# A change to a kernel

A Trainium2 kernel in Tile for eight cores. Each change is traced through the code before it is run; then its result is given, and at the end why.

## The reference

~~~python
import numpy as np
import jax
import jax.numpy as jnp
def _softmax(x, axis=-1):
    return jax.nn.softmax(x, axis=axis)
def _gelu(x):
    return jax.nn.gelu(x, approximate=True)
def _silu(x):
    return jax.nn.silu(x)
def _sigmoid(x):
    return jax.nn.sigmoid(x)
def _layernorm(x, axis=-1, eps=1e-05):
    m = jnp.mean(x, axis=axis, keepdims=True)
    v = jnp.var(x, axis=axis, keepdims=True)
    return (x - m) / jnp.sqrt(v + eps)
def _scatter_add(tgt, idx, src, axis=0):
    return tgt.at[idx].add(src)
def _segment_sum(src, seg, n):
    return jax.ops.segment_sum(src, seg, n)
kernel_name = 'mk_xattn_seq_d1_seqx_r2_1ab7d9'
def setup_float32(seed: int=0):
    np.random.seed(seed)
    _w = jnp.asarray
    def _rec_inputs():
        import jax
        import jax.numpy as jnp
        _rk = jax.random.key(0)
        x = -0.000125 + 0.9999 * jax.random.normal(jax.random.fold_in(_rk, 1), (4, 1024, 1024), jnp.float32)
        _lenS = 1024 - jax.random.randint(jax.random.fold_in(_rk, 7), (4,), 0, max(1, 1024 // 4) + 1, jnp.int32)
        _lenS2 = 2048 - jax.random.randint(jax.random.fold_in(_rk, 8), (4,), 0, max(1, 2048 // 4) + 1, jnp.int32)
        _ctx_1024P = jax.random.normal(jax.random.fold_in(_rk, 11), (4, 16, 512), jnp.float32)
        _ctx_1024c = jax.random.dirichlet(jax.random.fold_in(_rk, 511), 0.3 * jnp.ones((16,), jnp.float32), (4, 2048))
        _ctx_1024t = jnp.einsum('bsk,bkd->bsd', _ctx_1024c, _ctx_1024P)
        _ctx_1024t = _ctx_1024t * jax.lax.rsqrt(jnp.mean(jnp.square(_ctx_1024t)) + 1e-12) * 0.953939
        ctx_1024 = 4.13588e-05 + 0.999923 * (_ctx_1024t + 0.3 * jax.random.normal(jax.random.fold_in(_rk, 611), (4, 2048, 512), jnp.float32))
        return (x, ctx_1024)
    x, ctx_1024 = _rec_inputs()
    def _L0_xattn_setup():
        import jax, jax.numpy as jnp
        import numpy as np
        EPS = 1e-06
        def _rmsnorm(x, w):
            var = jnp.mean(jnp.square(x), axis=-1, keepdims=True)
            return x * jax.lax.rsqrt(var + EPS) * w
        key = jax.random.key(0)
        ks = jax.random.split(key, 6)
        B, N, M = (4, 2048, 1024)
        d_model, memory_dim = (1024, 512)
        hidden_states = jax.random.normal(ks[0], (B, N, d_model), dtype=jnp.float32)
        memory = jax.random.normal(ks[1], (B, M, memory_dim), dtype=jnp.float32)
        W_mem = jax.random.normal(ks[2], (d_model, memory_dim), dtype=jnp.float32) / np.sqrt(memory_dim)
        W_gate = jax.random.normal(ks[3], (d_model, 2 * d_model), dtype=jnp.float32) / np.sqrt(2 * d_model)
        b_gate = jax.random.normal(ks[4], (d_model,), dtype=jnp.float32) * 0.01
        norm_w = jnp.ones((d_model,), dtype=jnp.float32)
        return {'hidden_states': hidden_states, 'memory': memory, 'W_mem': W_mem, 'W_gate': W_gate, 'b_gate': b_gate, 'norm_w': norm_w}
    _L0_xattn_all = _L0_xattn_setup()
    _L0_xattn_in = {k: v for k, v in _L0_xattn_all.items() if k in ('W_mem', 'W_gate', 'b_gate', 'norm_w')}
    del _L0_xattn_all
    return {'x': x, 'ctx_1024': ctx_1024, 'L0_xattn_W_mem': _L0_xattn_in['W_mem'], 'L0_xattn_W_gate': _L0_xattn_in['W_gate'], 'L0_xattn_b_gate': _L0_xattn_in['b_gate'], 'L0_xattn_norm_w': _L0_xattn_in['norm_w']}
def reference_float32(x, ctx_1024, L0_xattn_W_mem, L0_xattn_W_gate, L0_xattn_b_gate, L0_xattn_norm_w):
    import jax
    import jax.numpy as jnp
    def _L0_xattn_ref(hidden_states, memory, W_mem, W_gate, b_gate, norm_w):
        import jax, jax.numpy as jnp
        import numpy as np
        EPS = 1e-06
        def _rmsnorm(x, w):
            var = jnp.mean(jnp.square(x), axis=-1, keepdims=True)
            return x * jax.lax.rsqrt(var + EPS) * w
        D = hidden_states.shape[-1]
        memory_proj = jnp.einsum('bme,de->bmd', memory, W_mem)
        scores = jnp.einsum('bnd,bmd->bnm', hidden_states, memory_proj) / jnp.sqrt(jnp.float32(D))
        attn = jax.nn.softmax(scores, axis=-1)
        memory_context = jnp.einsum('bnm,bmd->bnd', attn, memory_proj)
        gate_input = jnp.concatenate([hidden_states, memory_context], axis=-1)
        gate = jax.nn.sigmoid(jnp.einsum('bnf,df->bnd', gate_input, W_gate) + b_gate)
        fused = hidden_states + gate * memory_context
        return _rmsnorm(fused, norm_w)
    x = _L0_xattn_ref(x, ctx_1024, L0_xattn_W_mem, L0_xattn_W_gate, L0_xattn_b_gate, L0_xattn_norm_w)
    return x
_drawn_inputs = setup_float32
def setup_float32(seed=0):
    import zlib
    import numpy as np
    out = dict(_drawn_inputs(seed))
    spreads = {'L0_xattn_norm_w': (1.0, 0.2)}
    factors = {'L0_xattn_b_gate': 50.71}
    for name, (base, spread) in spreads.items():
        noise = np.random.default_rng([zlib.crc32(name.encode()), seed]).standard_normal(out[name].shape)
        drawn = base * np.exp(spread * noise) if base else spread * noise
        out[name] = jnp.asarray(drawn.astype(out[name].dtype))
    for name, factor in factors.items():
        out[name] = (out[name] * factor).astype(out[name].dtype)
    return out
def setup_inputs():
    return {k: jnp.asarray(v).astype(jnp.bfloat16) for k, v in setup_float32(0).items()}
def reference(**inputs):
    out = reference_float32(**{k: v.astype(jnp.float32) for k, v in inputs.items()})
    return jax.tree.map(lambda v: v.astype(jnp.bfloat16), out)
~~~

## The kernel

This version passes the check below.

~~~python
import contextlib
import itertools
import concourse.bass as bass
from concourse import mybir
from concourse.libnrt import PhysicalAddress, get_dma_mask_from_physical, logical_to_physical_core_id
BF = mybir.dt.bfloat16
F32 = mybir.dt.float32
ACT = mybir.ActivationFunctionType
ALU = mybir.AluOpType
AX = mybir.AxisListType
ENG = mybir.EngineType
def input_shard_spec():
    return {
        "x": (("core_a", "core_b"), "hbm", None),
        "ctx_1024": (("core_a", "core_b"), None, None),
    }
def kernel(tc, ins, outs):
    nc = tc.nc
    x, ctx = ins["x"], ins["ctx_1024"]
    wm, wg = ins["L0_xattn_W_mem"], ins["L0_xattn_W_gate"]
    bg, nw = ins["L0_xattn_b_gate"], ins["L0_xattn_norm_w"]
    out = outs[0]
    groups = [list(range(8))]
    with contextlib.ExitStack() as es:
        es.enter_context(nc.allow_non_contiguous_dma(reason="row broadcast"))
        big = es.enter_context(tc.tile_pool(name="big", bufs=1))
        work = es.enter_context(tc.tile_pool(name="work", bufs=2))
        small = es.enter_context(tc.tile_pool(name="small", bufs=4))
        ps = es.enter_context(tc.tile_pool(name="ps", bufs=3, space=bass.MemoryType.PSUM))
        es.enter_context(tc.manual_schedule(engines={ENG.PE, ENG.SP, ENG.Pool, ENG.DVE, ENG.Activation}))
        warm = big.tile([128, 512], BF, name="warm")
        nc.vector.memset(warm[:], 0.0)
        wps = ps.tile([128, 512], F32, name="wps", tag="t", bufs=2)
        for i in range(7):
            nc.tensor.matmul(wps[:], lhsT=warm[:, :128], rhs=warm[:], start=True, stop=True)
        mhalf = big.tile([128, 1], F32, name="mhalf")
        nc.gpsimd.memset(mhalf[:], -0.5)
        Wm = big.tile([128, 8, 512], BF, name="Wm")
        XT = big.tile([128, 8, 512], BF, name="XT")
        cT = big.tile([128, 4, 2048], BF, name="cT", tag="A")
        cN = big.tile([128, 16, 512], BF, name="cN")
        WmT = big.tile([128, 4, 1024], BF, name="WmT")
        WgT = big.tile([128, 8, 1024], BF, name="WgT")
        WsT = big.tile([128, 8, 128], BF, name="WsT")
        xN = big.tile([128, 4, 1024], BF, name="xN")
        nwb = big.tile([128, 1024], BF, name="nwb")
        bgb = big.tile([128, 1024], BF, name="bgb")
        Gm = big.tile([128, 4, 128], BF, name="Gm")
        GT = big.tile([128, 8, 4, 128], BF, name="GT")
        QT = big.tile([128, 4, 512], BF, name="QT")
        Pall = big.tile([128, 4, 2048], BF, name="Pall", tag="B")
        P = [Pall[:, i, :] for i in range(4)]
        PT = [big.tile([128, 16, 256], BF, name=f"PT{i}") for i in range(2)]
        CT = [big.tile([128, 4, 256], BF, name=f"CT{i}") for i in range(2)]
        wmr = wm.rearrange("(k p) e -> p k e", p=128)
        for a, b in ((0, 1), (1, 2), (2, 4), (4, 6), (6, 8)):
            nc.scalar.dma_start(out=Wm[:, a:b, :], in_=wmr[:, a:b, :])
            nc.sync.dma_start_transpose(out=XT[:, a:b, :], in_=x[0, :, 128 * a:128 * b])
        for c in range(4):
            nc.sync.dma_start_transpose(out=cT[:, :, 512 * c:512 * c + 512], in_=ctx[0, 512 * c:512 * c + 512, :])
        cr = ctx[0].rearrange("(t p) e -> p t e", p=128)
        for i in range(2):
            nc.sync.dma_start(out=cN[:, 8 * i:8 * i + 8, :], in_=cr[:, 8 * i:8 * i + 8, :])
        pid = nc.sync.partition_id()
        nc.sync.dma_start_transpose(out=WsT[:], in_=wg[bass.ds(pid * 128, 128), 1024:2048])
        outv = out[:, :, :].flatten().rearrange("(r q p d) -> q p r d", r=8, q=4, p=128)
        qps = [ps.tile([128, 512], F32, name=f"q{e}", tag="s" if e < 3 else "g", bufs=3) for e in range(4)]
        for k in range(8):
            for e in range(4):
                nc.tensor.matmul(qps[e][:], lhsT=Wm[:, k, 128 * e:128 * e + 128], rhs=XT[:, k, :],
                                 start=(k == 0), stop=(k == 7))
        for e in range(4):
            if e % 2:
                nc.scalar.activation(out=QT[:, e, :], in_=qps[e][:], func=ACT.Copy, scale=1.0 / 32)
            else:
                nc.vector.tensor_scalar(out=QT[:, e, :], in0=qps[e][:], scalar1=1.0 / 32, scalar2=None, op0=ALU.mult)
        nm = [small.tile([128, 4], F32, name=f"nm{i}", bufs=1) for i in range(4)]
        sm = [small.tile([128, 4], F32, name=f"sm{i}", bufs=1) for i in range(4)]
        fac = [small.tile([128, 4], F32, name=f"fac{i}", bufs=1) for i in range(4)]
        turn = itertools.count()
        def scores(qt, c):
            s = ps.tile([128, 512], F32, name="s", tag="sg"[next(turn) % 2], bufs=3)
            for e in range(4):
                nc.tensor.matmul(s[:], lhsT=QT[:, e, 128 * qt:128 * qt + 128], rhs=cT[:, e, 512 * c:512 * c + 512],
                                 start=(e == 0), stop=(e == 3))
            nc.vector.tensor_reduce(out=nm[qt][:, c:c + 1], in_=s[:], axis=AX.X, op=ALU.max, negate=True)
            if c == 3:
                gm = small.tile([128, 1], F32, name="gm")
                nc.vector.tensor_reduce(out=gm[:], in_=nm[qt][:], axis=AX.X, op=ALU.min)
                nc.scalar.activation(out=fac[qt][:], in_=nm[qt][:], func=ACT.Exp, bias=gm[:], scale=-1.0)
            nc.scalar.activation(out=P[qt][:, 512 * c:512 * c + 512], in_=s[:], func=ACT.Exp,
                                 bias=nm[qt][:, c:c + 1], scale=1.0, accum_out=sm[qt][:, c:c + 1])
        def row_factor(qt):
            tt = small.tile([128, 4], F32, name="tt")
            nc.vector.tensor_tensor(out=tt[:], in0=fac[qt][:], in1=sm[qt][:], op=ALU.mult)
            tot = small.tile([128, 1], F32, name="tot")
            nc.vector.tensor_reduce(out=tot[:], in_=tt[:], axis=AX.X, op=ALU.add)
            rec = small.tile([128, 1], F32, name="rec")
            nc.vector.reciprocal(rec[:], tot[:])
            nc.vector.tensor_scalar(out=fac[qt][:], in0=fac[qt][:], scalar1=rec[:], scalar2=None, op0=ALU.mult)
            p = P[qt]
            for c in (0, 1, 2):
                sl = slice(512 * c, 512 * c + 512)
                nc.vector.tensor_scalar(out=p[:, sl], in0=p[:, sl], scalar1=fac[qt][:, c:c + 1], scalar2=None, op0=ALU.mult)
            nc.scalar.activation(out=p[:, 1536:2048], in_=p[:, 1536:2048], func=ACT.Copy, scale=fac[qt][:, 3:4])
        def transpose_p(qt):
            nc.sync.dma_start_transpose(out=PT[qt // 2][:, :, (qt % 2) * 128:(qt % 2) * 128 + 128], in_=P[qt])
        def load_wgt(a, b):
            nc.sync.dma_start_transpose(out=WgT[:, :, a:b], in_=wg[a:b, 0:1024])
        def context(h):
            for eb in range(4):
                cp = ps.tile([128, 256], F32, name="cp", tag="t", bufs=2)
                for m in range(16):
                    nc.tensor.matmul(cp[:], lhsT=cN[:, m, 128 * eb:128 * eb + 128], rhs=PT[h][:, m, :],
                                     start=(m == 0), stop=(m == 15))
                if eb % 2:
                    nc.scalar.copy(out=CT[h][:, eb, :], in_=cp[:])
                else:
                    nc.vector.tensor_copy(out=CT[h][:, eb, :], in_=cp[:])
        for qt, c in ((0, 0), (1, 0), (0, 1), (1, 1), (0, 2), (0, 3), (1, 2)):
            scores(qt, c)
        row_factor(0)
        transpose_p(0)
        scores(1, 3)
        scores(2, 0)
        row_factor(1)
        transpose_p(1)
        nc.sync.dma_start_transpose(out=WmT[:], in_=wm[:, :])
        for qt, c in ((2, 1), (2, 2), (2, 3), (3, 0)):
            scores(qt, c)
        row_factor(2)
        transpose_p(2)
        load_wgt(0, 256)
        for c in (1, 2, 3):
            scores(3, c)
        row_factor(3)
        transpose_p(3)
        load_wgt(256, 512)
        load_wgt(512, 1024)
        nc.sync.dma_start(out=nwb[:], in_=nw[None, :].to_broadcast([128, 1024]))
        nc.sync.dma_start(out=bgb[:], in_=bg[None, :].to_broadcast([128, 1024]))
        gp = ps.tile([128, 4, 128], F32, name="gp", tag="g", bufs=3)
        for e in range(4):
            for k in range(8):
                nc.tensor.matmul(gp[:, e, :], lhsT=Wm[:, k, 128 * e:128 * e + 128], rhs=WsT[:, k, :],
                                 start=(k == 0), stop=(k == 7))
        nc.vector.tensor_copy(out=Gm[:], in_=gp[:])
        context(0)
        O = [big.tile([128, 8, 1024], BF, name=f"O{i}", tag=t) for i, t in enumerate(["A", "B", "C", "D"])]
        with tc.collective(replica_groups=groups, shared_outs=[GT[:]] + [o[:] for o in O], sems=29) as cc:
            inc = cc.remote_dma_broadcast_einops(GT[:], Gm[:], remote_sem=cc.sems[0], repeat="R p e f -> S p R e f")
            cc.wait_inc(cc.sems[0], inc, acquire=[GT[:]])
            nc.gpsimd.dma_start(out=xN[:], in_=x[0].rearrange("(t p) e -> p t e", p=128))
            context(1)
            senders = (1, 3, 5, 4, 7, 2, 6)
            def mm_x(qt, sl, lg):
                for k in range(8):
                    nc.tensor.matmul(lg[:], lhsT=XT[:, k, 128 * qt:128 * qt + 128], rhs=WgT[:, k, sl],
                                     start=(k == 0), stop=False)
            def mm_c(qt, sl, lg):
                h, o = qt // 2, (qt % 2) * 128
                for eb in range(4):
                    nc.tensor.matmul(lg[:], lhsT=CT[h][:, eb, o:o + 128], rhs=GT[:, sl.start // 128:sl.stop // 128, eb, :],
                                     start=False, stop=(eb == 3))
            def mm_m(qt, sl, mc):
                h, o = qt // 2, (qt % 2) * 128
                for eb in range(4):
                    nc.tensor.matmul(mc[:], lhsT=CT[h][:, eb, o:o + 128], rhs=WmT[:, eb, sl],
                                     start=(eb == 0), stop=(eb == 3))
            def gates(qt, splits):
                n = len(splits)
                g = work.tile([128, 1024], F32, name="g")
                ss = small.tile([128, n], F32, name="ss")
                v = small.tile([128, 1], F32, name="v")
                pre = small.tile([128, 1], F32, name="pre")
                sls = [slice(sum(splits[:i]), sum(splits[:i + 1])) for i in range(n)]
                lgs, mcs, th, u, f = {}, {}, {}, {}, {}
                def psum(i):
                    lgs[i] = ps.tile([128, splits[i]], F32, name="lg", tag="s", bufs=3)
                    mcs[i] = ps.tile([128, splits[i]], F32, name="mc", tag="g", bufs=3)
                def front(i):
                    lb = work.tile([128, splits[i]], F32, name="lb")
                    nc.vector.tensor_tensor(out=lb[:], in0=lgs[i][:], in1=bgb[:, sls[i]], op=ALU.add)
                    th[i] = work.tile([128, splits[i]], F32, name="th")
                    nc.scalar.activation(out=th[i][:], in_=lb[:], func=ACT.Tanh, scale=0.5)
                def mix(i):
                    u[i] = work.tile([128, splits[i]], F32, name="u")
                    nc.vector.scalar_tensor_tensor(out=u[i][:], in0=th[i][:], scalar=1.0, in1=mcs[i][:], op0=ALU.add, op1=ALU.mult)
                def residual(i):
                    f[i] = work.tile([128, splits[i]], F32, name="f")
                    nc.vector.scalar_tensor_tensor(out=f[i][:], in0=u[i][:], scalar=0.5, in1=xN[:, qt, sls[i]], op0=ALU.mult, op1=ALU.add)
                def square(i):
                    sq = work.tile([128, splits[i]], BF, name="sq")
                    nc.scalar.activation(out=sq[:], in_=f[i][:], func=ACT.Square, scale=1.0 / 32, accum_out=ss[:, i:i + 1])
                    (nc.vector if i == n - 1 else nc.gpsimd).tensor_tensor(out=g[:, sls[i]], in0=f[i][:], in1=nwb[:, sls[i]], op=ALU.mult)
                def presum(i):
                    if i == 0:
                        nc.vector.tensor_scalar(out=pre[:], in0=ss[:, 0:1], scalar1=1e-6, scalar2=None, op0=ALU.add)
                    else:
                        nc.vector.tensor_tensor(out=pre[:], in0=pre[:], in1=ss[:, i:i + 1], op=ALU.add)
                for i in range(n):
                    psum(i)
                    mm_x(qt, sls[i], lgs[i])
                    if qt or i:
                        mm_c(qt, sls[i], lgs[i])
                        mm_m(qt, sls[i], mcs[i])
                    else:
                        mm_m(qt, sls[i], mcs[i])
                        mm_c(qt, sls[i], lgs[i])
                front(0)
                mix(0)
                residual(0)
                square(0)
                front(1)
                mix(1)
                presum(0)
                if n == 3:
                    front(2)
                    residual(1)
                    square(1)
                    mix(2)
                    residual(2)
                    square(2)
                    presum(1)
                else:
                    residual(1)
                    square(1)
                nc.vector.scalar_tensor_tensor(out=v[:], in0=ss[:, n - 1:n], scalar=1.0, in1=pre[:], op0=ALU.mult, op1=ALU.add)
                rs = small.tile([128, 1], F32, name="rs")
                nc.gpsimd.tensor_tensor(out=rs[:], in0=v[:], in1=mhalf[:], op=ALU.pow)
                y = work.tile([128, 1024], BF, name="y")
                nc.vector.tensor_scalar(out=y[:, 0:640], in0=g[:, 0:640], scalar1=rs[:], scalar2=None, op0=ALU.mult)
                nc.scalar.activation(out=y[:, 640:1024], in_=g[:, 640:1024], func=ACT.Copy, scale=rs[:])
                sem = cc.sems[1 + 7 * qt:8 + 7 * qt]
                for arm in tc.SwitchCoreId([ENG.Pool], n=256):
                    rank = arm.logical % 8
                    ph = logical_to_physical_core_id(arm.logical - rank, arm.node_id_4, trn_type="TRN2")
                    pa = PhysicalAddress.from_phys(ph)
                    if rank:
                        cc.remote_dma(O[qt][:, rank, :], y[:], remote_sem=sem[rank - 1], pid=pa.pnc, routing_id=pa.rid,
                                      dma_engine_mask=get_dma_mask_from_physical(arm.pa.phys, ph))
                    else:
                        for r in senders:
                            mask = get_dma_mask_from_physical(
                                logical_to_physical_core_id(arm.logical + r, arm.node_id_4, trn_type="TRN2"), ph)
                            cc.wait_inc(sem[r - 1], mask.bit_count(), acquire=[O[qt][:, r, :]])
                nc.sync.dma_start(out=outv[qt][:, 0, :], in_=y[:], cond=(pid == 0))
                for r in senders:
                    nc.sync.dma_start(out=outv[qt][:, r, :], in_=O[qt][:, r, :], cond=(pid == 0))
            for qt in range(3):
                gates(qt, [512, 512])
            gates(3, [512, 384, 128])
~~~

## The check

Each version is built for the chip and then run in the instruction-level simulator with its race detector on. The run must end, and the outputs must be finite and agree with the reference within bounds. A version can fail by a data race, a semaphore race, a deadlock, NaN or inf, wrong values, a read of memory that it has not written, or a refusal by the build. The simulator fills memory that was never written with NaN and refuses most reads of bytes that still belong to an earlier tile. Tile gives a tile its slot at its first write; tiles of one tag take their slots in the order in which the code first writes them, while other ready work may be reordered; a deadlock over slots is found when the kernel is built. The race detector takes semaphore waits and drains, with what follows from them, as order. Queue order serves between TensorE's matmuls and transposes, except in the row-tile case below; on another engine it does not order a compute instruction's write after an earlier compute instruction's read, whatever the distance. It also counts as data races, when nothing orders them, two engines on one PSUM bank and 32-partition quadrant, reads included; two matmuls from different row tiles of one tiling mode into one bank and quadrant; and two Pool instructions in which different Q7 cores both read or both write the same 16 partitions, the cores being counted from each operand's start partition. A wait on an engine's compute instruction covers its earlier compute instructions. Most reads of SBUF or PSUM bytes last written under another tensor's name are refused, padding included.

## Change 1, to the kernel above

~~~diff
--- before.py
+++ after.py
@@ -35,6 +35,8 @@
             nc.tensor.matmul(wps[:], lhsT=warm[:, :128], rhs=warm[:], start=True, stop=True)
         mhalf = big.tile([128, 1], F32, name="mhalf")
         nc.gpsimd.memset(mhalf[:], -0.5)
+        one = big.tile([1, 128], BF, name="one")
+        nc.gpsimd.memset(one[:], 1.0)
         Wm = big.tile([128, 8, 512], BF, name="Wm")
         XT = big.tile([128, 8, 512], BF, name="XT")
         cT = big.tile([128, 4, 2048], BF, name="cT", tag="A")
@@ -146,13 +148,25 @@
                                  start=(k == 0), stop=(k == 7))
         nc.vector.tensor_copy(out=Gm[:], in_=gp[:])
         context(0)
-        O = [big.tile([128, 8, 1024], BF, name=f"O{i}", tag=t) for i, t in enumerate(["A", "B", "C", "D"])]
-        with tc.collective(replica_groups=groups, shared_outs=[GT[:]] + [o[:] for o in O], sems=29) as cc:
+        O = [big.tile([128, 8, 1024 if i < 3 else 1026], BF, name=f"O{i}", tag=t) for i, t in enumerate(["A", "B", "C", "D"])]
+        GH = big.tile([128, 4, 512], BF, name="GH")
+        nc.gpsimd.memset(GH[:], 0.0)
+        nc.gpsimd.memset(O[3][:], 0.0)
+        apid = nc.scalar.partition_id()
+        with tc.collective(replica_groups=groups, shared_outs=[GT[:], GH[:]] + [o[:] for o in O], sems=33) as cc:
             inc = cc.remote_dma_broadcast_einops(GT[:], Gm[:], remote_sem=cc.sems[0], repeat="R p e f -> S p R e f")
             cc.wait_inc(cc.sems[0], inc, acquire=[GT[:]])
             nc.gpsimd.dma_start(out=xN[:], in_=x[0].rearrange("(t p) e -> p t e", p=128))
             context(1)
-            senders = (1, 3, 5, 4, 7, 2, 6)
+            senders = (1, 2, 4, 5, 6, 3, 7)
+            early = (2, 6, 3, 7)
+            def arms():
+                for arm in tc.SwitchCoreId([ENG.Pool], n=256):
+                    rank = arm.logical % 8
+                    phys = [logical_to_physical_core_id(arm.logical - rank + r, arm.node_id_4, trn_type="TRN2") for r in range(8)]
+                    pa = PhysicalAddress.from_phys(phys[0])
+                    masks = [get_dma_mask_from_physical(p, phys[0]) if r else 0 for r, p in enumerate(phys)]
+                    yield rank, dict(pid=pa.pnc, routing_id=pa.rid, dma_engine_mask=masks[rank]), masks
             def mm_x(qt, sl, lg):
                 for k in range(8):
                     nc.tensor.matmul(lg[:], lhsT=XT[:, k, 128 * qt:128 * qt + 128], rhs=WgT[:, k, sl],
@@ -169,9 +183,10 @@
                                      start=(eb == 0), stop=(eb == 3))
             def gates(qt, splits):
                 n = len(splits)
+                last = n == 3
                 g = work.tile([128, 1024], F32, name="g")
+                gh = work.tile([128, 512], BF, name="gh", bufs=1)
                 ss = small.tile([128, n], F32, name="ss")
-                v = small.tile([128, 1], F32, name="v")
                 pre = small.tile([128, 1], F32, name="pre")
                 sls = [slice(sum(splits[:i]), sum(splits[:i + 1])) for i in range(n)]
                 lgs, mcs, th, u, f = {}, {}, {}, {}, {}
@@ -179,6 +194,10 @@
                     lgs[i] = ps.tile([128, splits[i]], F32, name="lg", tag="s", bufs=3)
                     mcs[i] = ps.tile([128, splits[i]], F32, name="mc", tag="g", bufs=3)
                 def front(i):
+                    if i == 2:
+                        th[i] = work.tile([128, splits[i]], F32, name="th")
+                        nc.scalar.activation(out=th[i][:], in_=lgs[i][:], func=ACT.Tanh, scale=0.5)
+                        return
                     lb = work.tile([128, splits[i]], F32, name="lb")
                     nc.vector.tensor_tensor(out=lb[:], in0=lgs[i][:], in1=bgb[:, sls[i]], op=ALU.add)
                     th[i] = work.tile([128, splits[i]], F32, name="th")
@@ -192,7 +211,8 @@
                 def square(i):
                     sq = work.tile([128, splits[i]], BF, name="sq")
                     nc.scalar.activation(out=sq[:], in_=f[i][:], func=ACT.Square, scale=1.0 / 32, accum_out=ss[:, i:i + 1])
-                    (nc.vector if i == n - 1 else nc.gpsimd).tensor_tensor(out=g[:, sls[i]], in0=f[i][:], in1=nwb[:, sls[i]], op=ALU.mult)
+                    dst = gh[:] if last and i == 0 else g[:, sls[i]]
+                    (nc.vector if i == n - 1 else nc.gpsimd).tensor_tensor(out=dst, in0=f[i][:], in1=nwb[:, sls[i]], op=ALU.mult)
                 def presum(i):
                     if i == 0:
                         nc.vector.tensor_scalar(out=pre[:], in0=ss[:, 0:1], scalar1=1e-6, scalar2=None, op0=ALU.add)
@@ -201,6 +221,8 @@
                 for i in range(n):
                     psum(i)
                     mm_x(qt, sls[i], lgs[i])
+                    if i == 2:
+                        nc.tensor.matmul(lgs[i][:], lhsT=one[:], rhs=bgb[0:1, sls[i]], start=False, stop=False)
                     if qt or i:
                         mm_c(qt, sls[i], lgs[i])
                         mm_m(qt, sls[i], mcs[i])
@@ -211,6 +233,13 @@
                 mix(0)
                 residual(0)
                 square(0)
+                if last:
+                    for rank, kw, masks in arms():
+                        if rank in early:
+                            cc.remote_dma(GH[:, early.index(rank), :], gh[:], remote_sem=cc.sems[29 + early.index(rank)], **kw)
+                        if rank == 0:
+                            for i, r in enumerate(early):
+                                cc.wait_inc(cc.sems[29 + i], masks[r].bit_count(), acquire=[GH[:, i, :]])
                 front(1)
                 mix(1)
                 presum(0)
@@ -225,28 +254,39 @@
                 else:
                     residual(1)
                     square(1)
-                nc.vector.scalar_tensor_tensor(out=v[:], in0=ss[:, n - 1:n], scalar=1.0, in1=pre[:], op0=ALU.mult, op1=ALU.add)
-                rs = small.tile([128, 1], F32, name="rs")
-                nc.gpsimd.tensor_tensor(out=rs[:], in0=v[:], in1=mhalf[:], op=ALU.pow)
-                y = work.tile([128, 1024], BF, name="y")
-                nc.vector.tensor_scalar(out=y[:, 0:640], in0=g[:, 0:640], scalar1=rs[:], scalar2=None, op0=ALU.mult)
-                nc.scalar.activation(out=y[:, 640:1024], in_=g[:, 640:1024], func=ACT.Copy, scale=rs[:])
+                y = work.tile([128, 1026], BF, name="y")
+                rs = y[:, 1024:1026].bitcast(F32)
+                nc.vector.tensor_tensor(out=pre[:], in0=ss[:, n - 1:n], in1=pre[:], op=ALU.add)
+                nc.gpsimd.tensor_tensor(out=rs, in0=pre[:], in1=mhalf[:], op=ALU.pow)
+                if last:
+                    nc.vector.tensor_scalar(out=y[:, 0:512], in0=gh[:], scalar1=rs, scalar2=None, op0=ALU.mult)
+                    nc.vector.tensor_scalar(out=y[:, 512:768], in0=g[:, 512:768], scalar1=rs, scalar2=None, op0=ALU.mult)
+                    nc.scalar.activation(out=y[:, 768:1024], in_=g[:, 768:1024], func=ACT.Copy, scale=rs)
+                else:
+                    nc.vector.tensor_scalar(out=y[:, 0:640], in0=g[:, 0:640], scalar1=rs, scalar2=None, op0=ALU.mult)
+                    nc.scalar.activation(out=y[:, 640:1024], in_=g[:, 640:1024], func=ACT.Copy, scale=rs)
                 sem = cc.sems[1 + 7 * qt:8 + 7 * qt]
-                for arm in tc.SwitchCoreId([ENG.Pool], n=256):
-                    rank = arm.logical % 8
-                    ph = logical_to_physical_core_id(arm.logical - rank, arm.node_id_4, trn_type="TRN2")
-                    pa = PhysicalAddress.from_phys(ph)
-                    if rank:
-                        cc.remote_dma(O[qt][:, rank, :], y[:], remote_sem=sem[rank - 1], pid=pa.pnc, routing_id=pa.rid,
-                                      dma_engine_mask=get_dma_mask_from_physical(arm.pa.phys, ph))
+                for rank, kw, masks in arms():
+                    if rank and last and rank in early:
+                        cc.remote_dma(O[qt][:, rank, 512:1026].bitcast(F32), y[:, 512:1026].bitcast(F32), remote_sem=sem[rank - 1], **kw)
+                    elif rank:
+                        cc.remote_dma(O[qt][:, rank, 0:1024], y[:, 0:1024], remote_sem=sem[rank - 1], **kw)
                     else:
                         for r in senders:
-                            mask = get_dma_mask_from_physical(
-                                logical_to_physical_core_id(arm.logical + r, arm.node_id_4, trn_type="TRN2"), ph)
-                            cc.wait_inc(sem[r - 1], mask.bit_count(), acquire=[O[qt][:, r, :]])
-                nc.sync.dma_start(out=outv[qt][:, 0, :], in_=y[:], cond=(pid == 0))
-                for r in senders:
-                    nc.sync.dma_start(out=outv[qt][:, r, :], in_=O[qt][:, r, :], cond=(pid == 0))
+                            part = slice(512, 1026) if last and r in early else slice(0, 1024)
+                            cc.wait_inc(sem[r - 1], masks[r].bit_count(), acquire=[O[qt][:, r, part]])
+                if last:
+                    nc.scalar.dma_start(out=outv[qt][:, 0, :], in_=y[:, 0:1024], cond=(apid == 0))
+                    for r in senders:
+                        if r in early:
+                            nc.vector.tensor_scalar(out=O[qt][:, r, 0:512], in0=GH[:, early.index(r), :],
+                                                    scalar1=O[qt][:, r, 1024:1026].bitcast(F32), scalar2=None, op0=ALU.mult)
+                            nc.sync.dma_start(out=outv[qt][:, r, :], in_=O[qt][:, r, 0:1024], cond=(pid == 0))
+                        else:
+                            nc.scalar.dma_start(out=outv[qt][:, r, :], in_=O[qt][:, r, 0:1024], cond=(apid == 0))
+                else:
+                    for r in (0,) + senders:
+                        nc.sync.dma_start(out=outv[qt][:, r, :], in_=O[qt][:, r, 0:1024] if r else y[:, 0:1024], cond=(pid == 0))
             for qt in range(3):
                 gates(qt, [512, 512])
             gates(3, [512, 384, 128])
~~~

### Trace

1. Hunks in order.
- Setup: new `one` [1,128] BF, set to 1.0 by Pool.
- Before the collective: `O[3]` becomes 1026 wide, `GH` [128,4,512] is added, both are zeroed by Pool; `apid` is read on ACT; `shared_outs` gains `GH`; sems go from 29 to 33.
- `senders` is reordered; `early` and the generator `arms()` are new.
- `gates`: `last`, `gh` (bufs=1); `v` removed.
- `front(2)`: tanh straight from PSUM; the bias now comes from a K=1 matmul.
- `square(0)` of the last gate writes `gh`; an early send follows it.
- Tail: `rs` lives in `y[:,1024:1026]`; `y` scaling is split differently; early ranks send columns 512:1026; core 0 rebuilds 0:512; output DMAs of the last gate are split over SP and ACT.

2. Space. The `big` pool in bytes per partition: warm 1024, mhalf 4, Wm 8192, XT 8192, A 16384, cN 16384, WmT 8192, WgT 16384, WsT 2048, xN 8192, nwb and bgb 4096, Gm 1024, GT 8192, QT 4096, B 16384, PT 16384, CT 4096, C 16384, D 8*1026*2 = 16416, GH 4096, one 256. Sum 176420. The `work` pool: g 8192, lb, th, u, f 16384, sq 2048, y 4104, gh 1024, sum 31752. The `small` pool: 192 + 4*44 = 368. Total 208540. Rounding each row to 32 bytes adds 28 + 56 + 784, giving 209408. The Trainium skill's SBUF page gives about 208 KiB usable, 212992 bytes. It fits with about 3.5 KB left. PSUM tags are unchanged: t 2, s 3, g 3, eight banks.

3. Semaphores. `sem = cc.sems[1 + 7 * qt:8 + 7 * qt]` at qt=3 covers 22..28. The early ones are `cc.sems[29 + early.index(rank)]`, 29..32, so 33 is exact. Rank 2 raises 29, rank 6 raises 30, rank 3 raises 31, rank 7 raises 32; core 0 waits `cc.sems[29 + i]` with `r` in the same order. The count is `masks[r].bit_count()`, and the sender's mask is `masks[rank]` from the same `phys` list, so both sides agree. `phys[rank]` is the physical id of `arm.logical`, which stands for the former `arm.pa.phys`. No semaphore has two senders.

4. Early switch: can it block for ever? Core 0's Pool stops there until ranks 2, 6, 3 and 7 have sent `gh`. Their `gh` needs `f[0]`, which needs GT and local data. Core 0 has already issued its GT broadcast earlier in its Pool order. No later act of core 0 is needed by the senders. The waits only run toward core 0. Ranks 1, 4 and 5 and the unused cases emit nothing in this switch, so their arms are empty; how the builder treats an empty arm is not printed.

5. `GH` and `O[3]` on cores other than 0. The rebuild `tensor_scalar(out=O[qt][:, r, 0:512], in0=GH[...], scalar1=O[qt][:, r, 1024:1026]...)` has no condition, so seven cores run it without receiving anything. Would they read NaN? `nc.gpsimd.memset(GH[:], 0.0)` and `nc.gpsimd.memset(O[3][:], 0.0)` wrote every byte under those names; 0*0 is finite. Closed by the memsets.

6. Could a remote write into core 0 meet its memset? Both tensors are in `shared_outs`, and the memsets precede the `with`. Remote writers start only inside the collective; `O[0]` and `O[1]` depend on the same entry handshake to wait for `cT` and `Pall` readers in tags A and B. The handshake's code is not printed, but the memsets are traced accesses of listed outputs before it.

7. Core 0's rebuild. Its GH read follows `acquire=[GH[:, i, :]]`; its scalar read follows `acquire=[O[qt][:, r, part]]` with part 512:1026. It writes 0:512, which no early rank sends in the last gate. For r=2, the SP DMA reads 0:1024: the low half from DVE, the high half from the acquire. For r=1 the full 0:1024 arrives remotely and ACT sends it out. Each of seven ranks plus rank 0 goes out once, on one queue, to distinct `outv` rows.

8. Bitcasts. Row r of `O[3]` starts at r*2052 bytes, a multiple of 4; column 512 is at 1024 bytes and 1024 at 2048, so fp32 views are aligned. 514 BF columns become 257 fp32 on both sides. Nothing reads the two halves of `rs` as bf16: output reads stop at 1024.

9. `rs` and `y`. Pool's pow writes `y[:,1024:1026]` first, which takes the y slot. At qt=2 it waits for y of qt=0, whose last readers are the Pool sends and SP's output at qt=0. SP's queue up to that DMA needs only acquires that Pool performed earlier; no cycle. ACT and DVE then read `rs` as an fp32 pointer and write disjoint ranges: 0:640 and 640:1024, or 0:512, 512:768 and 768:1024. Together they cover 0:1024.

10. Sum. `pre` = ss0 + 1e-6, then + ss1 at n=3, then + the last column in place, as an elementwise add. At n=2, presum(0) then ss1. `mhalf` gives power -0.5. This equals the former `v`. Pool reads SBUF operands only.

11. The last gate's `g`. `square(0)` fills `gh`, so `g[:,0:512]` is never written in gate 3; is it read? The readers take 512:768 and 768:1024. Pool writes 512:896 at i=1, DVE writes 896:1024 at i=2. Closed. For qt 0..2 `gh` is declared but neither written nor read, so under the first-write rule it takes no slot and cannot hold the single one.

12. Bias matmul. `lhsT=one[:]` is [1,128], `rhs=bgb[0:1, 896:1024]` is [1,128], output [128,128] at partition 0; both operands start at partition 0. It lies between `mm_x` (start at k=0) and `mm_c` with start=False, so it adds bias to all 128 rows, as the Trainium skill's PSUM page describes for a matmul without `first_mm`. Could K=1 count as another row tile into the same bank? The race concerns different row tiles of one tiling mode; this operand starts at row 0, overlapping the full-array matmuls' rows, and no matmul here starts at another row tile. `one` was set by Pool long before; `bgb` was loaded by SP.

13. `front(2)`: ACT reads `lgs[2]`, a legal PSUM read, after `mm_c` stops. Its bank holds lg alone; `mcs[2]` is in another tag. `lb` is simply skipped. `th[2]` takes th[0]'s slot, read by mix(0) before it. `f[2]` takes f[0]'s slot after both readers in square(0). The bias is inside before scale 0.5, so the value is the same.

14. Precision. `gh` rounds f*nw to bf16 before scaling by fp32 rs, a second rounding near 2^-9 relative; bf16 output tolerates that. Core 0's own `y` uses `gh` as well.

15. Queue and condition checks. `apid` is produced on ACT and used by `nc.scalar.dma_start(..., cond=(apid == 0))`; `pid` stays with SP. These DMAs follow ACT's `y` write; Tile supplies the waits. The DVE rebuilds come after core 0's Pool waits, and no Pool step waits on them.

16. Weighing. The riskiest new access is the unconditional rebuild reading `GH` and the rs columns; the memsets close it on other cores and the acquires on core 0. Residual doubts are the empty switch arms, the K=1 matmul's row-tile label and the collective's unseen entry handshake. No step reached a fault; the forecast is a pass.

Verdict before the run: it passes the check (chance of passing: 82 in 100).

### Result

The version passed the check.

## Why change 1 passed

A near version produced NaN or inf:

~~~text
concourse.bass_interp.WorkerFailure: Worker process crashed during simulation: 7 (exit code 1)
Worker 7 raised bass_rust.NonfiniteError: y_2506 has 1 nan elements, 0.0015199416342412452%
~~~

From that version to this one:

~~~diff
--- before.py
+++ after.py
@@ -269,5 +269,5 @@
                 for rank, kw, masks in arms():
                     if rank and last and rank in early:
-                        cc.remote_dma(O[qt][:, rank, 512:1026], y[:, 512:1026], remote_sem=sem[rank - 1], **kw)
+                        cc.remote_dma(O[qt][:, rank, 512:1026].bitcast(F32), y[:, 512:1026].bitcast(F32), remote_sem=sem[rank - 1], **kw)
                     elif rank:
                         cc.remote_dma(O[qt][:, rank, 0:1024], y[:, 0:1024], remote_sem=sem[rank - 1], **kw)
~~~

The riskiest place is the tail of `y`. `rs = y[:, 1024:1026].bitcast(F32)` stores an fp32 scale in two bf16 columns, and the last gate of the early ranks sends them with 512:1024. As bf16, the low half of the scale is 16 arbitrary mantissa bits; when its exponent bits are all ones and its fraction is not zero it reads as NaN.

The near version sent `y[:, 512:1026]` as bf16. The message says that `y_2506` has 1 NaN element, 0.0015199416342412452%. That is 1 in 65792 = 128 * 514, exactly the sent slice. Worker 7 is rank 6, an early rank. The instruction is not named, but this `cc.remote_dma` is the only printed read of that width, and the two versions differ in it alone.

In the passing version `y[:, 512:1026].bitcast(F32)` gives 257 fp32 elements: the scale is read whole, and each pair of finite bf16 values has an exponent that is not all ones, since its upper half is a finite bf16. The destination `O[qt][:, rank, 512:1026].bitcast(F32)` matches. The deciding rule comes from the message: the simulator checks a read's elements in the dtype of the operand. `scalar1=O[qt][:, r, 1024:1026].bitcast(F32)` then recovers the scale.

On a chip. No chip run of this version is shown, and a pass in the simulator leaves that open.

The trace in hindsight. The forecast was right. Step 8 decided it with "Nothing reads the two halves of `rs` as bf16", but it looked at alignment and did not say that a bf16 read could show NaN; step 16 ranked another access first.

Step 4 is false at "Core 0's Pool stops there": on a slot of `cc.sems`, as here, `cc.wait_inc` without `block_collective=True` executes nothing and holds no engine. Step 9 is false at "acquires that Pool performed earlier", and step 15 at "come after core 0's Pool waits": it is core 0's later accesses to the acquired buffers that wait for the count here, not these calls on Pool. Step 4 also errs at "the unused cases emit nothing": every case takes `rank = arm.logical % 8`, so an unused case whose rank is 0 or early emits as that rank does. Step 3's "No semaphore has two senders" holds for `sem` and the four early ones, but not for `cc.sems[0]`, which the broadcasts of all eight cores raise.

Recounted and right: 208540 and 209408 bytes, 33 semaphores, 257 elements. The result settles the doubts about empty arms, the row-tile label and the entry handshake for the simulator only.

To carry over. When a change packs an fp32 value into the spare columns of a bf16 tile and sends both by DMA, check the dtype of every operand that covers those columns: a bf16 view can show NaN where the fp32 value is finite.
